# A change to a kernel

A Trainium2 kernel in Tile. Each change is traced through the code before it is run; then its result is given, and at the end why.

## The inputs

From the reference program:

~~~python
kernel_name = 'mk_adj_preln_d4_adj_256_4c0c42'
~~~

The reference program's inputs, by name, type and shape:

~~~text
x: float32 [32, 512, 256]
adj: int32 [512, 512]
L0_gnn_W: float32 [256, 256]
L0_gnn_a: float32 [512, 1]
L1_gnn_W: float32 [256, 256]
L1_gnn_a: float32 [512, 1]
L2_gnn_W: float32 [256, 256]
L2_gnn_a: float32 [4, 128]
L3_gnn_mlp1_w: float32 [256, 512]
L3_gnn_mlp1_b: float32 [512]
L3_gnn_mlp2_w: float32 [512, 256]
L3_gnn_mlp2_b: float32 [256]
L3_gnn_W_fc: float32 [512, 512]
L3_gnn_a_fc: float32 [1024, 1]
L3_gnn_W_hand: float32 [256, 256]
L3_gnn_a_hand: float32 [512, 1]
~~~

## The kernel

This version passes the check below.

~~~python
from contextlib import ExitStack
import concourse.bass as bass
import concourse.tile as tile
from concourse import mybir
from concourse.masks import make_identity
from concourse._compat import with_exitstack
FP = mybir.dt.float32
BF = mybir.dt.bfloat16
I32 = mybir.dt.int32
AF = mybir.ActivationFunctionType
OP = mybir.AluOpType
AX = mybir.AxisListType
EPS = 1.0e-5
P = 128
LIMIT = 2.0e17
NEG = -(2.0 ** 100)
@with_exitstack
def fast(ctx, tc, flag, x, adj, w0, a0, w1, a1, w2, a2, mlp1_w, mlp1_b, mlp2_w, mlp2_b,
         w_fc, a_fc, w_hand, a_hand, out):
    nc = tc.nc
    B, N, F = x.shape
    NT = N // P
    KF = F // P
    H = mlp1_w.shape[1]
    KH = H // P
    NH = a2.shape[0]
    D = F // NH
    NS = 4
    LEAD = 20
    const = ctx.enter_context(tc.tile_pool(name="const", bufs=1))
    work = ctx.enter_context(tc.tile_pool(name="work", bufs=2))
    psum = ctx.enter_context(tc.tile_pool(name="psum", bufs=1, space=bass.MemoryType.PSUM))
    def bank():
        return psum.tile([P, N], FP, tag="b", name="b", bufs=8)
    ident = const.tile([P, P], FP, name="ident")
    make_identity(nc, ident)
    neg_half = const.tile([P, NT], FP, name="neg_half")
    nc.vector.memset(neg_half, -0.5)
    minus1 = const.tile([P, 1], FP, name="minus1")
    nc.vector.memset(minus1, -1.0)
    seen = const.tile([P, 5 * B], FP, name="seen")
    def load_x(b):
        t = work.tile([P, NT, F], FP, tag="x", name="x", bufs=NS + 1)
        nc.sync.dma_start(t, x[b].rearrange("(t p) f -> p t f", p=P))
        return t
    xts = {b: load_x(b) for b in range(NS)}
    def load_a(a, alpha, name):
        ft = a.shape[0] // (2 * P)
        t = const.tile([P, ft, 3], FP, name=name)
        for s, c in ((0, 2), (1, 0)):
            nc.sync.dma_start(
                t[:, :, c:c + 1],
                a[s * ft * P:(s + 1) * ft * P, :].rearrange("(t p) o -> p t o", p=P),
            )
        nc.vector.tensor_scalar_mul(t[:, :, 1:2], t[:, :, 0:1], alpha - 1.0)
        nc.vector.tensor_scalar_mul(t[:, :, 2:3], t[:, :, 2:3], 1.0 - alpha)
        return t
    def project(dst, block, kt, a_cols):
        ft, n = a_cols.shape[1], a_cols.shape[2]
        for k in range(kt):
            p = bank()
            for f in range(ft):
                nc.tensor.transpose(p[:, f * P:(f + 1) * P], block(k, f), ident)
            wT = work.tile([P, N], FP, tag="y", name="wT", bufs=8)
            nc.scalar.copy(wT[:, :ft * P], p[:, :ft * P])
            q = bank()
            for f in range(ft):
                nc.tensor.matmul(
                    q[:, :n], wT[:, f * P:(f + 1) * P], a_cols[:, f, :], start=(f == 0), stop=(f == ft - 1)
                )
            d = dst(k)
            nc.vector.tensor_copy(d, q[:, :n] if len(d.shape) == 2 else q[:, :n].rearrange("p (h c) -> p h c", c=3))
    def load_w(w, a, alpha, name):
        kt, cols = w.shape[0] // P, w.shape[1]
        t = const.tile([P, kt, cols + 3], FP, name=name)
        wr = w.rearrange("(k p) f -> p k f", p=P)
        for c in range(0, cols, F):
            nc.sync.dma_start(t[:, :, c + (3 if c else 0):c + (3 if c else 0) + F], wr[:, :, c:c + F])
        a_cols = load_a(a, alpha, name + "a")
        def block(k, f):
            c = f * P + (3 if f * P >= F else 0)
            return t[:, k, c:c + P]
        project(lambda k: t[:, k, F:F + 3], block, kt, a_cols)
        return t
    W0 = load_w(w0, a0, 0.2, "W0")
    adj_sb = work.tile([P, NT, N], I32, tag="w", name="adj", bufs=5)
    nc.sync.dma_start(adj_sb, adj.rearrange("(t p) j -> p t j", p=P))
    pos = work.tile([P, NT, N], FP, tag="w", name="pos", bufs=5)
    nc.vector.tensor_scalar(pos, adj_sb, 0.0, None, op0=OP.is_gt)
    own = work.tile([P, NT, N], FP, tag="w", name="own", bufs=5)
    nc.gpsimd.affine_select(
        out=own, in_=pos, pattern=[[P, NT], [-1, N]], base=0, channel_multiplier=1,
        compare_op=OP.not_equal, fill=1.0,
    )
    maskT = const.tile([P, NT, N], BF, name="maskT")
    for j in range(NT):
        p = bank()
        for t in range(NT):
            nc.tensor.transpose(p[:, t * P:(t + 1) * P], own[:, t, j * P:(j + 1) * P], ident)
        nc.scalar.copy(maskT[:, j, :], p)
    differ = const.tile([P, 2], FP, name="differ")
    nc.vector.tensor_tensor(own, own, pos, op=OP.subtract)
    nc.vector.tensor_reduce(differ[:, 0:1], own, AX.XY, OP.max)
    nc.vector.tensor_scalar(own, adj_sb, 0.0, None, op0=OP.not_equal)
    nc.vector.tensor_tensor(own, own, pos, op=OP.subtract)
    nc.vector.tensor_reduce(differ[:, 1:2], own, AX.XY, OP.max)
    W1 = load_w(w1, a1, 0.01, "W1")
    CH = D + 3
    W2 = const.tile([P, KF, NH, CH], FP, name="W2")
    raw2 = work.tile([P, KF, F], FP, tag="y2", name="raw2", bufs=4)
    nc.sync.dma_start(raw2, w2.rearrange("(k p) f -> p k f", p=P))
    nc.vector.tensor_copy(W2[:, :, :, :D], raw2.rearrange("p k (h d) -> p k h d", d=D))
    A2 = const.tile([P, KF, NH * 3], FP, name="A2")
    nc.vector.memset(A2, 0.0)
    for h in range(NH):
        t, r = divmod(h * D, P)
        for s, c in ((0, 2), (1, 0)):
            nc.sync.dma_start(
                A2[r:r + D, t, h * 3 + c:h * 3 + c + 1],
                a2[h:h + 1, s * D:(s + 1) * D].rearrange("o d -> d o"),
            )
    A2v = A2.rearrange("p k (h c) -> p (k h) c", c=3)
    nc.vector.tensor_scalar_mul(A2v[:, :, 1:2], A2v[:, :, 0:1], -0.8)
    nc.vector.tensor_scalar_mul(A2v[:, :, 2:3], A2v[:, :, 2:3], 0.8)
    project(lambda k: W2[:, k, :, D:], lambda k, f: raw2[:, k, f * P:(f + 1) * P], KF, A2)
    WM1 = const.tile([P, KF, H], FP, name="WM1")
    nc.sync.dma_start(WM1, mlp1_w.rearrange("(k p) f -> p k f", p=P))
    WFC = load_w(w_fc, a_fc, 0.2, "WFC")
    WM2 = const.tile([P, KH, F], FP, name="WM2")
    nc.sync.dma_start(WM2, mlp2_w.rearrange("(k p) f -> p k f", p=P))
    WHA = load_w(w_hand, a_hand, 0.2, "WHA")
    b1 = const.tile([P, KH], FP, name="bias1")
    b2 = const.tile([P, KF], FP, name="bias2")
    with nc.allow_non_contiguous_dma(reason="bias vectors onto partitions"):
        nc.sync.dma_start(b1, mlp1_b.rearrange("(t p) -> p t", p=P))
        nc.sync.dma_start(b2, mlp2_b.rearrange("(t p) -> p t", p=P))
    def small(shape, name):
        return work.tile([P] + shape, FP, tag=name, name=name, bufs=2 * NS)
    def norm_t(xt):
        st = small([NT, 6], "st")
        mv = small([NT, 2], "mv")
        for t in range(NT):
            nc.vector.bn_stats(st[:, t, :], xt[:, t, :])
            nc.vector.bn_aggr(mv[:, t, :], st[:, t, :])
        rs = small([NT], "rs")
        nc.gpsimd.tensor_scalar_add(rs, mv[:, :, 1], EPS)
        nc.gpsimd.tensor_tensor(rs, rs, neg_half, OP.pow)
        yield
        xn = work.tile([P, NT, F], FP, tag="xn", name="xn", bufs=3)
        for t in range(NT):
            nc.vector.tensor_scalar(
                xn[:, t, :], xt[:, t, :], mv[:, t, 0:1], rs[:, t:t + 1], op0=OP.subtract, op1=OP.mult
            )
        yield
        hT = work.tile([P, KF, N], FP, tag="hT", name="hT", bufs=3)
        for k in range(KF):
            p = bank()
            for t in range(NT):
                nc.tensor.transpose(p[:, t * P:(t + 1) * P], xn[:, t, k * P:(k + 1) * P], ident)
            nc.scalar.activation(hT[:, k, :], p, AF.Relu)
        yield
        return hT
    noted = iter(range(5 * B))
    def note(e):
        c = next(noted)
        nc.vector.tensor_reduce(seen[:, c:c + 1], e, AX.XY, OP.max)
    def values(hT, w):
        v = work.tile([P, NT, F + 3], FP, tag="v", name="v", bufs=3)
        for t in range(NT):
            ps = bank()
            for k in range(KF):
                nc.tensor.matmul(
                    ps[:, :F + 3], hT[:, k, t * P:(t + 1) * P], w[:, k, :], start=(k == 0), stop=(k == KF - 1)
                )
            nc.scalar.activation(v[:, t, F:], ps[:, F:F + 3], AF.Exp)
            pj = v[:, t, F:F + 1]
            nc.scalar.activation(v[:, t, :F], ps[:, :F], AF.Copy, scale=pj)
            if t % 2:
                yield
        note(v[:, :, F:])
        return v
    def linear_t(inT, w, bias, name):
        kt, ft = inT.shape[1], w.shape[2] // P
        o = work.tile([P, ft, N], FP, tag=name, name=name, bufs=2)
        for f in range(ft):
            p = bank()
            for k in range(kt):
                nc.tensor.matmul(p, w[:, k, f * P:(f + 1) * P], inT[:, k, :], start=(k == 0), stop=(k == kt - 1))
            nc.scalar.activation(o[:, f, :], p, AF.Relu, bias=bias[:, f:f + 1])
            yield
        return o
    def weights(r_col, t_col, masked=True):
        r = bank()
        for t in range(NT):
            nc.tensor.transpose(r[:, t * P:(t + 1) * P], r_col(t).to_broadcast([P, P]), ident)
        wt = work.tile([P, NT, N], FP, tag="w", name="w", bufs=5)
        for j in range(NT):
            if masked:
                nc.vector.scalar_tensor_tensor(
                    wt[:, j, :], r, t_col(j), maskT[:, j, :], op0=OP.max, op1=OP.mult
                )
            else:
                nc.vector.tensor_scalar(wt[:, j, :], r, t_col(j), None, op0=OP.max)
        return wt
    def pair():
        return work.tile([P, 2, F], FP, tag="y", name="y", bufs=8)
    def aggregate(p, wt, t, rhs):
        for j in range(NT):
            nc.tensor.matmul(p, wt[:, j, t * P:(t + 1) * P], rhs(j), start=(j == 0), stop=(j == NT - 1))
    def reciprocal(den):
        r = small([1], "rden") if len(den.shape) == 2 else small([NH, 1], "rden4")
        nc.vector.reciprocal(r, den)
        return r
    def plain(hT, w):
        v = yield from values(hT, w)
        wt = weights(lambda t: v[:, t, F + 2:F + 3], lambda j: v[:, j, F + 1:F + 2])
        yield
        return v, wt
    def averages(v, wt, t):
        p = bank()
        aggregate(p[:, :F + 1], wt, t, lambda j: v[:, j, :F + 1])
        return p[:, :F], reciprocal(p[:, F:F + 1])
    def add_elu(xr, r, q):
        nc.vector.scalar_tensor_tensor(r, q, 1.0, r, op0=OP.min, op1=OP.add)
        nc.vector.scalar_tensor_tensor(xr, r, -1.0, xr, op0=OP.add, op1=OP.add)
    def elu2_plus1(r, q):
        nc.vector.tensor_scalar_min(q, q, 1.0)
        nc.scalar.activation(q, q, AF.Exp, bias=minus1)
        nc.gpsimd.tensor_tensor(r, r, q, op=OP.add)
    def layer0(xt):
        v, wt = yield from plain((yield from norm_t(xt)), W0)
        for t0 in range(0, NT, 2):
            r, q = pair(), pair()
            for i in range(2):
                p, rd = averages(v, wt, t0 + i)
                nc.scalar.activation(q[:, i, :], p, AF.Exp, scale=rd)
                nc.scalar.activation(r[:, i, :], p, AF.Relu, scale=rd)
            add_elu(xt[:, t0:t0 + 2, :], r, q)
            yield
    def layer1(xt):
        v, wt = yield from plain((yield from norm_t(xt)), W1)
        for t0 in range(0, NT, 2):
            r = pair()
            for i in range(2):
                p, rd = averages(v, wt, t0 + i)
                nc.scalar.activation(r[:, i, :], p, AF.Relu, scale=rd)
            xr = xt[:, t0:t0 + 2, :]
            nc.gpsimd.tensor_tensor(xr, xr, r, op=OP.add)
            yield
    def layer2(xt):
        hT = yield from norm_t(xt)
        v = work.tile([P, NT, NH, CH], FP, tag="v2", name="v2", bufs=2)
        for t in range(NT):
            ps = bank()
            for k in range(KF):
                nc.tensor.matmul(
                    ps[:, :NH * CH], hT[:, k, t * P:(t + 1) * P], W2[:, k, :, :], start=(k == 0), stop=(k == KF - 1)
                )
            pv = ps[:, :NH * CH].rearrange("p (h c) -> p h c", c=CH)
            nc.scalar.activation(v[:, t, :, D:], pv[:, :, D:], AF.Exp)
            nc.vector.tensor_tensor(
                v[:, t, :, :D], pv[:, :, :D], v[:, t, :, D:D + 1].to_broadcast([P, NH, D]), op=OP.mult
            )
            if t % 2:
                yield
        note(v.rearrange("p t h c -> p (t h) c")[:, :, D:])
        ys = [pair(), pair()]
        for h in range(NH):
            wt = weights(lambda t: v[:, t, h, D + 2:D + 3], lambda j: v[:, j, h, D + 1:D + 2])
            yield
            p = bank()
            for t in range(NT):
                aggregate(p[:, t * (D + 1):(t + 1) * (D + 1)], wt, t, lambda j: v[:, j, h, :D + 1])
            pv = p[:, :NT * (D + 1)].rearrange("p (t c) -> p t c", c=D + 1)
            r = reciprocal(pv[:, :, D:])
            for i in range(2):
                nc.vector.tensor_tensor(
                    ys[i][:, :, h * D:(h + 1) * D], pv[:, 2 * i:2 * i + 2, :D],
                    r[:, 2 * i:2 * i + 2, :].to_broadcast([P, 2, D]), op=OP.mult
                )
            yield
        for i in range(2):
            y, q = ys[i], pair()
            nc.scalar.activation(q, y, AF.Exp)
            nc.scalar.activation(y, y, AF.Relu)
            add_elu(xt[:, 2 * i:2 * i + 2, :], y, q)
        yield
    def layer3(xt):
        oT = yield from linear_t((yield from norm_t(xt)), WM1, b1, "oT")
        v = work.tile([P, NT, H + 3], FP, tag="v3", name="v3", bufs=2)
        for t in range(NT):
            ps = [bank(), bank()]
            for c, n in ((0, F + 3), (1, F)):
                for k in range(KH):
                    nc.tensor.matmul(
                        ps[c][:, :n], oT[:, k, t * P:(t + 1) * P], WFC[:, k, c * (F + 3):c * (F + 3) + n],
                        start=(k == 0), stop=(k == KH - 1),
                    )
            nc.scalar.activation(v[:, t, F:F + 3], ps[0][:, F:F + 3], AF.Exp)
            pj = v[:, t, F:F + 1]
            for c in range(2):
                nc.scalar.activation(
                    v[:, t, c * (F + 3):c * (F + 3) + F], ps[c][:, :F], AF.Copy, scale=pj
                )
            yield
        note(v[:, :, F:F + 3])
        wt = weights(lambda t: v[:, t, F + 2:F + 3], lambda j: v[:, j, F + 1:F + 2], masked=False)
        yield
        ys = []
        for t in range(NT):
            y, q = pair(), pair()
            for c, n in ((0, F + 1), (1, F)):
                ps = bank()
                aggregate(ps[:, :n], wt, t, lambda j: v[:, j, c * (F + 3):c * (F + 3) + n])
                if c == 0:
                    rd = reciprocal(ps[:, F:F + 1])
                nc.scalar.activation(q[:, c, :], ps[:, :F], AF.Exp, scale=rd)
                nc.scalar.activation(y[:, c, :], ps[:, :F], AF.Relu, scale=rd)
            elu2_plus1(y, q)
            ys.append(y)
            yield
        for f in range(KH):
            p = bank()
            for t in range(NT):
                nc.tensor.transpose(
                    p[:, t * P:(t + 1) * P], ys[t].rearrange("p a f -> p (a f)")[:, f * P:(f + 1) * P], ident
                )
            nc.vector.scalar_tensor_tensor(oT[:, f, :], p, -1.0, oT[:, f, :], op0=OP.add, op1=OP.add)
            if f % 2:
                yield
        rT = yield from linear_t(oT, WM2, b2, "rT")
        v, wt = yield from plain(rT, WHA)
        for t0 in range(0, NT, 2):
            y, q = pair(), pair()
            for i in range(2):
                p, rd = averages(v, wt, t0 + i)
                nc.scalar.activation(q[:, i, :], p, AF.Exp, scale=rd)
                nc.scalar.activation(y[:, i, :], p, AF.Relu, scale=rd)
            elu2_plus1(y, q)
            p = bank()
            for i in range(2):
                for k in range(KF):
                    nc.tensor.transpose(
                        p[:, (i * KF + k) * P:(i * KF + k + 1) * P], rT[:, k, (t0 + i) * P:(t0 + i + 1) * P], ident
                    )
            yf = y.rearrange("p a f -> p (a f)")
            nc.vector.scalar_tensor_tensor(yf, p, -1.0, yf, op0=OP.add, op1=OP.add)
            nc.scalar.activation(y, y, AF.Relu)
            xr = xt[:, t0:t0 + 2, :]
            nc.gpsimd.tensor_tensor(xr, xr, y, op=OP.add)
            yield
    def batch(b):
        xt = xts.pop(b)
        for layer in (layer0, layer1, layer2, layer3):
            if layer is layer3 and b + NS < B:
                xts[b + NS] = load_x(b + NS)
            yield from layer(xt)
        nc.sync.dma_start(out[b].rearrange("(t p) f -> p t f", p=P), xt)
    def stream(first):
        for b in range(first, B, NS):
            yield from batch(b)
    live = []
    for i in range(NS):
        live.append(stream(i))
        if i + 1 < NS:
            for _ in range(LEAD):
                for g in live:
                    next(g)
    while live:
        for g in list(live):
            if next(g, live) is live:
                live.remove(g)
    worst = const.tile([P, 3], FP, name="worst")
    nc.vector.tensor_reduce(worst[:, 0:1], seen, AX.X, OP.max)
    nc.vector.tensor_scalar(worst[:, 0:1], worst[:, 0:1], LIMIT, None, op0=OP.is_gt)
    nc.vector.tensor_copy(worst[:, 1:3], differ)
    bad = const.tile([P, 1], FP, name="bad")
    nc.vector.tensor_reduce(bad, worst, AX.X, OP.max)
    p = bank()
    nc.tensor.transpose(p[:1, :P], bad, ident)
    one = const.tile([1, 1], FP, name="one")
    nc.vector.tensor_reduce(one, p[:1, :P], AX.X, OP.max)
    nc.vector.tensor_scalar(flag, one, 0.5, None, op0=OP.is_gt)
@with_exitstack
def general(
    ctx: ExitStack,
    tc: tile.TileContext,
    x: bass.AP,
    adj: bass.AP,
    w0: bass.AP,
    a0: bass.AP,
    w1: bass.AP,
    a1: bass.AP,
    w2: bass.AP,
    a2: bass.AP,
    mlp1_w: bass.AP,
    mlp1_b: bass.AP,
    mlp2_w: bass.AP,
    mlp2_b: bass.AP,
    w_fc: bass.AP,
    a_fc: bass.AP,
    w_hand: bass.AP,
    a_hand: bass.AP,
    out: bass.AP,
):
    nc = tc.nc
    B, N, F = x.shape
    P = 128
    NT = N // P
    KF = F // P
    H = mlp1_w.shape[1]
    KH = H // P
    NH = a2.shape[0]
    D = F // NH
    NS = 1
    const = ctx.enter_context(tc.tile_pool(name="const", bufs=1))
    work = ctx.enter_context(tc.tile_pool(name="work", bufs=2))
    psum = ctx.enter_context(tc.tile_pool(name="psum", bufs=1, space=bass.MemoryType.PSUM))
    def bank_tr():
        return psum.tile([P, NT, P], FP, tag="tr", name="tr", bufs=4)
    def bank_mm():
        return psum.tile([P, N], FP, tag="mm", name="mm", bufs=2)
    def bank_av():
        return psum.tile([P, N], FP, tag="av", name="av", bufs=2)
    ident = const.tile([P, P], FP, name="ident")
    make_identity(nc, ident)
    neg_half = const.tile([P, NT], FP, name="neg_half")
    nc.vector.memset(neg_half, -0.5)
    minus1 = const.tile([P, 1], FP, name="minus1")
    nc.vector.memset(minus1, -1.0)
    adj_sb = work.tile([P, NT, N], I32, tag="u", name="adj", bufs=4)
    nc.sync.dma_start(adj_sb, adj.rearrange("(t p) j -> p t j", p=P))
    m_pos = const.tile([P, NT, N], BF, name="m_pos")
    nc.vector.tensor_scalar(m_pos, adj_sb, 0.0, NEG, op0=OP.is_le, op1=OP.mult)
    m_nz = const.tile([P, NT, N], BF, name="m_nz")
    nc.vector.tensor_scalar(m_nz, adj_sb, 0.0, NEG, op0=OP.is_equal, op1=OP.mult)
    m_self = const.tile([P, NT, N], BF, name="m_self")
    nc.gpsimd.affine_select(
        out=m_self, in_=m_pos, pattern=[[P, NT], [-1, N]], base=0, channel_multiplier=1,
        compare_op=OP.not_equal, fill=0.0,
    )
    row_nz = const.tile([P, NT], FP, name="row_nz")
    nc.vector.tensor_reduce(row_nz, m_nz, AX.X, OP.max)
    nc.vector.tensor_scalar(row_nz, row_nz, -0.5, None, op0=OP.is_gt)
    def load_w(w, name, extra):
        kt, cols = w.shape[0] // P, w.shape[1]
        t = const.tile([P, kt, cols + extra], FP, name=name)
        nc.sync.dma_start(t[:, :, :cols], w.rearrange("(k p) f -> p k f", p=P))
        return t
    def project(dst, wt, a_cols, cols):
        kt, ft, n = wt.shape[1], cols // P, dst.shape[2]
        for k in range(kt):
            p = bank_tr()
            for f in range(ft):
                nc.tensor.transpose(p[:, f, :], wt[:, k, f * P:(f + 1) * P], ident)
            wT = work.tile([P, NT, P], FP, tag="e", name="wT", bufs=4)
            nc.scalar.copy(wT[:, :ft, :], p[:, :ft, :])
            q = bank_mm()
            for f in range(ft):
                nc.tensor.matmul(q[:, :n], wT[:, f, :], a_cols[:, f, :], start=(f == 0), stop=(f == ft - 1))
            nc.vector.tensor_copy(dst[:, k, :], q[:, :n])
    def load_a(a, name):
        ft = a.shape[0] // (2 * P)
        t = const.tile([P, ft, 2], FP, name=name)
        for s in range(2):
            nc.sync.dma_start(
                t[:, :, s:s + 1],
                a[s * ft * P:(s + 1) * ft * P, :].rearrange("(t p) o -> p t o", p=P),
            )
        return t
    W0 = load_w(w0, "W0", 2)
    project(W0[:, :, F:], W0, load_a(a0, "A0"), F)
    W1 = load_w(w1, "W1", 2)
    project(W1[:, :, F:], W1, load_a(a1, "A1"), F)
    W2 = load_w(w2, "W2", 2 * NH)
    A2 = const.tile([P, KF, 2 * NH], FP, name="A2")
    nc.vector.memset(A2, 0.0)
    for h in range(NH):
        t, r = divmod(h * D, P)
        for s in range(2):
            nc.sync.dma_start(
                A2[r:r + D, t, s * NH + h:s * NH + h + 1],
                a2[h:h + 1, s * D:(s + 1) * D].rearrange("o d -> d o"),
            )
    project(W2[:, :, F:], W2, A2, F)
    WM1 = load_w(mlp1_w, "WM1", 0)
    WFC = load_w(w_fc, "WFC", 2)
    project(WFC[:, :, H:], WFC, load_a(a_fc, "AFC"), H)
    WM2 = load_w(mlp2_w, "WM2", 0)
    WHA = load_w(w_hand, "WHA", 2)
    project(WHA[:, :, F:], WHA, load_a(a_hand, "AHA"), F)
    b1 = const.tile([P, KH], FP, name="b1")
    b2 = const.tile([P, KF], FP, name="b2")
    with nc.allow_non_contiguous_dma(reason="bias vectors onto partitions"):
        nc.sync.dma_start(b1, mlp1_b.rearrange("(t p) -> p t", p=P))
        nc.sync.dma_start(b2, mlp2_b.rearrange("(t p) -> p t", p=P))
    def small(shape, name):
        return work.tile([P] + shape, FP, tag=name, name=name, bufs=4)
    def norm_t(xt):
        st = small([NT, 6], "st")
        mv = small([NT, 2], "mv")
        for t in range(NT):
            nc.vector.bn_stats(st[:, t, :], xt[:, t, :])
            nc.vector.bn_aggr(mv[:, t, :], st[:, t, :])
        ve = small([NT], "ve")
        nc.gpsimd.tensor_scalar_add(ve, mv[:, :, 1], EPS)
        rs = small([NT], "rs")
        nc.gpsimd.tensor_tensor(rs, ve, neg_half, OP.pow)
        yield
        xn = work.tile([P, NT, F], FP, tag="xn", name="xn")
        for t in range(NT):
            nc.vector.tensor_scalar(
                xn[:, t, :], xt[:, t, :], mv[:, t, 0:1], rs[:, t:t + 1], op0=OP.subtract, op1=OP.mult
            )
        hT = work.tile([P, KF, N], FP, tag="hT", name="hT")
        for k in range(KF):
            p = bank_tr()
            for t in range(NT):
                nc.tensor.transpose(p[:, t, :], xn[:, t, k * P:(k + 1) * P], ident)
            nc.scalar.activation(hT[:, k, :], p.rearrange("p t i -> p (t i)"), AF.Relu)
        yield
        return hT
    def linear(inT, w, cols):
        kt = inT.shape[1]
        hs = work.tile([P, NT, cols], FP, tag="hs", name="hs", bufs=NS)
        for t in range(NT):
            n = min(cols, N)
            p = bank_mm()
            for k in range(kt):
                nc.tensor.matmul(
                    p[:, :n], inT[:, k, t * P:(t + 1) * P], w[:, k, :n], start=(k == 0), stop=(k == kt - 1)
                )
            if t % 2 == 0:
                nc.scalar.copy(hs[:, t, :n], p[:, :n])
            else:
                nc.vector.tensor_copy(hs[:, t, :n], p[:, :n])
            yield
        if cols > N:
            r = cols - N
            p = bank_mm()
            for t in range(NT):
                for k in range(kt):
                    nc.tensor.matmul(
                        p[:, t * r:(t + 1) * r], inT[:, k, t * P:(t + 1) * P], w[:, k, N:],
                        start=(k == 0), stop=(k == kt - 1),
                    )
            nc.vector.tensor_copy(hs[:, :, N:], p[:, :NT * r].rearrange("p (t r) -> p t r", r=r))
        return hs
    def linear_t(inT, w, bias, name):
        kt, ft = inT.shape[1], w.shape[2] // P
        o = work.tile([P, ft, N], FP, tag=name, name=name, bufs=2)
        for f in range(ft):
            p = bank_mm()
            for k in range(kt):
                nc.tensor.matmul(p, w[:, k, f * P:(f + 1) * P], inT[:, k, :], start=(k == 0), stop=(k == kt - 1))
            nc.scalar.activation(o[:, f, :], p, AF.Relu, bias=bias[:, f:f + 1])
            yield
        return o
    def logits(hs, i_col, j_col, alpha, mask):
        s_i = hs[:, :, i_col]
        p = bank_tr()
        for t in range(NT):
            nc.tensor.transpose(p[:, t, :], hs[:, t, j_col:j_col + 1].to_broadcast([P, P]), ident)
        sj = work.tile([P, N], FP, tag="sj", name="sj", bufs=3)
        nc.scalar.copy(sj, p.rearrange("p t i -> p (t i)"))
        yield
        asi = small([NT], "asi")
        nc.vector.tensor_scalar_mul(asi, s_i, alpha)
        nz = small([NT], "nz")
        nm = small([NT], "nm")
        if mask is None:
            mx = small([1], "mx1")
            nc.vector.tensor_reduce(mx, sj, AX.X, OP.max)
            nc.vector.tensor_scalar(nz, s_i, mx, -1.0, op0=OP.add, op1=OP.mult)
            rows = [sj] * NT
            u = work.tile([P, NT, N], FP, tag="u", name="w", bufs=4)
        else:
            u = work.tile([P, NT, N], FP, tag="u", name="u", bufs=4)
            for t in range(NT):
                nc.gpsimd.tensor_add(u[:, t, :], sj, mask[:, t, :])
            mx = small([NT], "mx")
            nc.vector.tensor_reduce(mx, u, AX.X, OP.max)
            nc.vector.scalar_tensor_tensor(nz, mx, -1.0, s_i, op0=OP.mult, op1=OP.subtract)
            rows = [u[:, t, :] for t in range(NT)]
        nc.vector.scalar_tensor_tensor(nm, nz, alpha, nz, op0=OP.mult, op1=OP.min)
        yield
        return rows, u, asi, nm
    def weights(hs, i_col, alpha, rows, w, asi, nm):
        den = small([NT], "den")
        for t in range(NT):
            e = work.tile([P, N], FP, tag="e", name="e", bufs=4)
            nc.scalar.activation(e, rows[t], AF.Identity, bias=asi[:, t:t + 1], scale=alpha)
            nc.vector.scalar_tensor_tensor(e, rows[t], hs[:, t, i_col:i_col + 1], e, op0=OP.add, op1=OP.max)
            nc.scalar.activation(w[:, t, :], e, AF.Exp, bias=nm[:, t:t + 1], accum_out=den[:, t:t + 1])
            if t % 2:
                yield
        rden = small([NT], "rden")
        nc.vector.reciprocal(rden, den)
        wT = work.tile([P, NT, N], FP, tag="wT", name="wT")
        for j in range(NT):
            p = bank_tr()
            for t in range(NT):
                nc.tensor.transpose(p[:, t, :], w[:, t, j * P:(j + 1) * P], ident)
            src = p.rearrange("p t i -> p (t i)")
            if j % 2 == 0:
                nc.vector.tensor_copy(wT[:, j, :], src)
            else:
                nc.scalar.copy(wT[:, j, :], src)
            if j % 2:
                yield
        return wT, rden
    def attention(hs, i_col, j_col, alpha, mask):
        lg = yield from logits(hs, i_col, j_col, alpha, mask)
        return (yield from weights(hs, i_col, alpha, *lg))
    def aggregate(p, wT, hs, t, c0, c1):
        for j in range(NT):
            nc.tensor.matmul(
                p, wT[:, j, t * P:(t + 1) * P], hs[:, j, c0:c1], start=(j == 0), stop=(j == NT - 1)
            )
    def ytile():
        return work.tile([P, N], FP, tag="y", name="y", bufs=8)
    def etile():
        return work.tile([P, N], FP, tag="el", name="el", bufs=3)
    def elu_plus1(y, twice):
        q = etile()
        nc.vector.tensor_scalar_min(q, y, 0.0)
        nc.scalar.activation(q, q, AF.Exp)
        if twice:
            nc.scalar.activation(q, q, AF.Exp, bias=minus1)
        nc.vector.scalar_tensor_tensor(y, y, 0.0, q, op0=OP.max, op1=OP.add)
    TP = N // F
    def averages(wT, rden, hs, t0):
        p = bank_av()
        for i in range(TP):
            aggregate(p[:, i * F:(i + 1) * F], wT, hs, t0 + i, 0, F)
        y = ytile()
        for i in range(TP):
            s = rden[:, t0 + i:t0 + i + 1]
            nc.vector.tensor_scalar_mul(y[:, i * F:(i + 1) * F], p[:, i * F:(i + 1) * F], s)
        return y
    def rows_of(xt, t0):
        return xt[:, t0:t0 + TP, :].rearrange("p t f -> p (t f)")
    def layer0(xt):
        hs = yield from linear((yield from norm_t(xt)), W0, F + 2)
        wT, rden = yield from attention(hs, F, F + 1, 0.2, m_self)
        for t0 in range(0, NT, TP):
            y = averages(wT, rden, hs, t0)
            elu_plus1(y, False)
            xr = rows_of(xt, t0)
            nc.vector.scalar_tensor_tensor(xr, y, -1.0, xr, op0=OP.add, op1=OP.add)
            yield
    def layer1(xt):
        hs = yield from linear((yield from norm_t(xt)), W1, F + 2)
        wT, rden = yield from attention(hs, F, F + 1, 0.01, m_nz)
        for t0 in range(0, NT, TP):
            y = averages(wT, rden, hs, t0)
            xr = rows_of(xt, t0)
            nc.vector.scalar_tensor_tensor(xr, y, 0.0, xr, op0=OP.max, op1=OP.add)
            yield
    def layer2(xt):
        hs = yield from linear((yield from norm_t(xt)), W2, F + 2 * NH)
        ys = [ytile() for _ in range(0, NT, TP)]
        ahead = yield from logits(hs, F, F + NH, 0.2, m_nz)
        for h in range(NH):
            lg = ahead
            if h + 1 < NH:
                ahead = yield from logits(hs, F + h + 1, F + NH + h + 1, 0.2, m_nz)
            wT, rden = yield from weights(hs, F + h, 0.2, *lg)
            rz = small([NT], "rz")
            nc.vector.tensor_mul(rz, rden, row_nz)
            p = bank_av()
            for t in range(NT):
                aggregate(p[:, t * D:(t + 1) * D], wT, hs, t, h * D, (h + 1) * D)
            for i, y in enumerate(ys):
                t0 = i * TP
                nc.vector.tensor_mul(
                    y.rearrange("p (t f) -> p t f", f=F)[:, :, h * D:(h + 1) * D],
                    p[:, t0 * D:(t0 + TP) * D].rearrange("p (t d) -> p t d", d=D),
                    rz[:, t0:t0 + TP].unsqueeze(2).to_broadcast([P, TP, D]),
                )
            yield
        for i, y in enumerate(ys):
            elu_plus1(y, False)
            xr = rows_of(xt, i * TP)
            nc.vector.scalar_tensor_tensor(xr, y, -1.0, xr, op0=OP.add, op1=OP.add)
            yield
    def layer3(xt):
        oT = yield from linear_t((yield from norm_t(xt)), WM1, b1, "oT")
        hs = yield from linear(oT, WFC, H + 2)
        wT, rden = yield from attention(hs, H, H + 1, 0.2, None)
        ys = []
        for t in range(NT):
            p = bank_av()
            aggregate(p, wT, hs, t, 0, H)
            y = ytile()
            nc.vector.tensor_scalar_mul(y, p, rden[:, t:t + 1])
            elu_plus1(y, True)
            ys.append(y)
            yield
        for f in range(KH):
            p = bank_tr()
            for t in range(NT):
                nc.tensor.transpose(p[:, t, :], ys[t][:, f * P:(f + 1) * P], ident)
            nc.vector.scalar_tensor_tensor(
                oT[:, f, :], p.rearrange("p t i -> p (t i)"), -1.0, oT[:, f, :], op0=OP.add, op1=OP.add
            )
        yield
        rT = yield from linear_t(oT, WM2, b2, "rT")
        hs = yield from linear(rT, WHA, F + 2)
        wT, rden = yield from attention(hs, F, F + 1, 0.2, m_pos)
        for t0 in range(0, NT, TP):
            y = averages(wT, rden, hs, t0)
            elu_plus1(y, True)
            p = bank_tr()
            pf = p.rearrange("p t i -> p (t i)")
            for i in range(TP):
                for k in range(KF):
                    nc.tensor.transpose(
                        p[:, i * KF + k, :], rT[:, k, (t0 + i) * P:(t0 + i + 1) * P], ident
                    )
            nc.vector.scalar_tensor_tensor(y, pf, -1.0, y, op0=OP.add, op1=OP.add)
            xr = rows_of(xt, t0)
            nc.vector.scalar_tensor_tensor(xr, y, 0.0, xr, op0=OP.max, op1=OP.add)
            yield
    with tc.For_i(0, B, 1) as b:
        xt = work.tile([P, NT, F], FP, tag="x", name="x", bufs=1)
        nc.sync.dma_start(xt, x[bass.ds(b, 1)].rearrange("b (t p) f -> p (b t) f", p=P))
        for layer in (layer0, layer1, layer2, layer3):
            for _ in layer(xt):
                pass
        nc.sync.dma_start(out[bass.ds(b, 1)].rearrange("b (t p) f -> p (b t) f", p=P), xt)
@with_exitstack
def kernel_body(ctx: ExitStack, tc: tile.TileContext, *args):
    nc = tc.nc
    keep = ctx.enter_context(tc.tile_pool(name="keep", bufs=1))
    flag = keep.tile([1, 1], I32, name="flag")
    fast(tc, flag, *args)
    bad = nc.values_load(flag[0:1, 0:1], min_val=0, max_val=1)
    with tc.If(bad > 0):
        general(tc, *args)
_INS = [
    "x", "adj", "L0_gnn_W", "L0_gnn_a", "L1_gnn_W", "L1_gnn_a", "L2_gnn_W", "L2_gnn_a",
    "L3_gnn_mlp1_w", "L3_gnn_mlp1_b", "L3_gnn_mlp2_w", "L3_gnn_mlp2_b",
    "L3_gnn_W_fc", "L3_gnn_a_fc", "L3_gnn_W_hand", "L3_gnn_a_hand",
]
def kernel(**inputs):
    import numpy as _np
    import concourse.bacc as _bacc
    from concourse.bass_utils import run_bass_kernel_spmd as _run
    nc = _bacc.Bacc("TRN2", target_bir_lowering=False, num_devices=1)
    arrays, args = {}, []
    for name in _INS:
        a = _np.ascontiguousarray(inputs[name])
        arrays[f"in_{name}_dram"] = a
        args.append(
            nc.dram_tensor(f"in_{name}_dram", a.shape, mybir.dt.from_np(a.dtype), kind="ExternalInput").ap()
        )
    args.append(nc.dram_tensor("out_0_dram", arrays["in_x_dram"].shape, FP, kind="ExternalOutput").ap())
    with tile.TileContext(nc) as tc:
        kernel_body(tc, *args)
    r = _run(nc, [arrays], core_ids=[0])
    return r.results[0]["out_0_dram"]
~~~

## The check

Each version is built for the chip and then run in the instruction-level simulator with its race detector on. The run must end, and the outputs must be finite and agree with the reference within bounds. A version can fail by a data race, a semaphore race, a deadlock, NaN or inf, wrong values, a read of memory that it has not written, or a refusal by the build. The simulator fills memory that was never written with NaN and refuses most reads of bytes that still belong to an earlier tile. Tile gives a tile its slot at its first write; tiles of one tag take their slots in the order in which the code first writes them, while other ready work may be reordered; a deadlock over slots is found when the kernel is built.

## Change 1, to the kernel above

~~~diff
--- before.py
+++ after.py
@@ -30,6 +30,7 @@
     const = ctx.enter_context(tc.tile_pool(name="const", bufs=1))
     work = ctx.enter_context(tc.tile_pool(name="work", bufs=2))
     psum = ctx.enter_context(tc.tile_pool(name="psum", bufs=1, space=bass.MemoryType.PSUM))
+    dram = ctx.enter_context(tc.tile_pool(name="dram", bufs=1, space=bass.MemoryType.DRAM))
     def bank():
         return psum.tile([P, N], FP, tag="b", name="b", bufs=8)
     ident = const.tile([P, P], FP, name="ident")
@@ -83,11 +84,11 @@
         project(lambda k: t[:, k, F:F + 3], block, kt, a_cols)
         return t
     W0 = load_w(w0, a0, 0.2, "W0")
-    adj_sb = work.tile([P, NT, N], I32, tag="w", name="adj", bufs=5)
+    adj_sb = work.tile([P, NT, N], I32, tag="w", name="adj", bufs=4)
     nc.sync.dma_start(adj_sb, adj.rearrange("(t p) j -> p t j", p=P))
-    pos = work.tile([P, NT, N], FP, tag="w", name="pos", bufs=5)
+    pos = work.tile([P, NT, N], FP, tag="w", name="pos", bufs=4)
     nc.vector.tensor_scalar(pos, adj_sb, 0.0, None, op0=OP.is_gt)
-    own = work.tile([P, NT, N], FP, tag="w", name="own", bufs=5)
+    own = work.tile([P, NT, N], FP, tag="w", name="own", bufs=4)
     nc.gpsimd.affine_select(
         out=own, in_=pos, pattern=[[P, NT], [-1, N]], base=0, channel_multiplier=1,
         compare_op=OP.not_equal, fill=1.0,
@@ -107,7 +108,7 @@
     W1 = load_w(w1, a1, 0.01, "W1")
     CH = D + 3
     W2 = const.tile([P, KF, NH, CH], FP, name="W2")
-    raw2 = work.tile([P, KF, F], FP, tag="y2", name="raw2", bufs=4)
+    raw2 = work.tile([P, KF, F], FP, tag="hT", name="raw2", bufs=3)
     nc.sync.dma_start(raw2, w2.rearrange("(k p) f -> p k f", p=P))
     nc.vector.tensor_copy(W2[:, :, :, :D], raw2.rearrange("p k (h d) -> p k h d", d=D))
     A2 = const.tile([P, KF, NH * 3], FP, name="A2")
@@ -189,11 +190,20 @@
             nc.scalar.activation(o[:, f, :], p, AF.Relu, bias=bias[:, f:f + 1])
             yield
         return o
-    def weights(r_col, t_col, masked=True):
-        r = bank()
-        for t in range(NT):
-            nc.tensor.transpose(r[:, t * P:(t + 1) * P], r_col(t).to_broadcast([P, P]), ident)
-        wt = work.tile([P, NT, N], FP, tag="w", name="w", bufs=5)
+    def spread(cols):
+        n = cols.shape[1]
+        row = dram.tile([n, NT, P], FP, tag=f"row{n}", name=f"row{n}", bufs=NS)
+        with nc.allow_non_contiguous_dma(reason="a column into a row"):
+            for h in range(n):
+                nc.sync.dma_start(row[h].rearrange("t p -> p t"), cols[:, h, :])
+        out = []
+        for h in range(n):
+            r = work.tile([P, N], FP, tag="r", name="r", bufs=8)
+            nc.sync.dma_start(r, row[h].rearrange("t p -> (t p)").partition_broadcast(P))
+            out.append(r)
+        return out
+    def weights(r, t_col, masked=True):
+        wt = work.tile([P, NT, N], FP, tag="w", name="w", bufs=4)
         for j in range(NT):
             if masked:
                 nc.vector.scalar_tensor_tensor(
@@ -213,7 +223,9 @@
         return r
     def plain(hT, w):
         v = yield from values(hT, w)
-        wt = weights(lambda t: v[:, t, F + 2:F + 3], lambda j: v[:, j, F + 1:F + 2])
+        r = spread(v[:, :, F + 2:F + 3].rearrange("p t o -> p o t"))
+        yield
+        wt = weights(r[0], lambda j: v[:, j, F + 1:F + 2])
         yield
         return v, wt
     def averages(v, wt, t):
@@ -264,9 +276,11 @@
             if t % 2:
                 yield
         note(v.rearrange("p t h c -> p (t h) c")[:, :, D:])
+        rows = spread(v[:, :, :, D + 2].rearrange("p t h -> p h t"))
+        yield
         ys = [pair(), pair()]
         for h in range(NH):
-            wt = weights(lambda t: v[:, t, h, D + 2:D + 3], lambda j: v[:, j, h, D + 1:D + 2])
+            wt = weights(rows[h], lambda j: v[:, j, h, D + 1:D + 2])
             yield
             p = bank()
             for t in range(NT):
@@ -304,7 +318,9 @@
                 )
             yield
         note(v[:, :, F:F + 3])
-        wt = weights(lambda t: v[:, t, F + 2:F + 3], lambda j: v[:, j, F + 1:F + 2], masked=False)
+        r = spread(v[:, :, F + 2:F + 3].rearrange("p t o -> p o t"))
+        yield
+        wt = weights(r[0], lambda j: v[:, j, F + 1:F + 2], masked=False)
         yield
         ys = []
         for t in range(NT):
~~~

### Trace

1. The hunks in order.
 - A DRAM pool `dram` is added.
 - `adj`, `pos` and `own`, tag "w", go from 5 to 4 bufs.
 - `raw2` moves from tag "y2" (4 bufs) to tag "hT" (3 bufs).
 - `weights` loses its PSUM bank and four transposes; a new `spread` writes columns to DRAM tiles `row1`/`row4` (`bufs=NS`) and reads each back as an SBUF tile of tag "r" (8 bufs). `wt` gets 4 bufs.
 - `plain`, `layer2` and `layer3` call `spread`, and each gains one `yield` before `weights`.

2. Shapes. `pair()` is [P,2,F], and layer 3 stores H columns in it, so H=2F. Two pairs cover all t, so NT=4 and N=512. The general path gives `TP = N // F`, and with F=256: KF=2, H=512, KH=4. `small([NH, 1], "rden4")` must match `pv[:, :, D:]` of [P,NT,1], so NH=4 and D=64.

3. Space per partition. "r" adds 8 x 2048 = 16384 bytes. "w" drops one slot of 4x512x4 = 8192, and "y2" drops 4 x 2048 = 8192. The net is zero. `raw2` needs 2048 bytes in an "hT" slot of 4096, so it fits.

4. Does `spread` deliver the right values? `v[:, :, F + 2:F + 3].rearrange("p t o -> p o t")` is [P,1,4], and `cols[:, 0, :]` is [P,4]. It goes to `row[0]` viewed "p t", so `row[0][t,i] = v[i,t,F+2]`. The broadcast read gives r[p, t*128+i] = v[i,t,F+2], as the removed transposes did. In layer 2, `v[:, :, :, D + 2]` is [P,4,4], and row h holds head h. The columns were written by the Exp activations before. The values agree.

5. Is the DRAM round trip ordered? The Trainium skill's DMA page says two DMAs on one queue are not ordered and a semaphore wait is needed. `row` is a pool tile written and then read under one name, so Tile places that wait. The r operand of `scalar_tensor_tensor` now lies in SBUF beside `maskT`, both starting at partition 0, so the vector engine page's quadrant hang does not arise.

6. The added yields alter the interleaving of the four streams, so the slots must be recounted. Segments up to each yield, new version:
 - Layer 0: norm 1-3, values 4-5, spread 6, weights 7, averages 8-9.
 - Layer 1: the same, at 10-18.
 - Layer 2: norm 19-21, values 22-23, spread 24, then per head weights/aggregate 25-32, final 33.
 - Layer 3: norm 34-36, `linear_t` 37-40, v 41-44, spread 45, weights 46, t loop 47-50, f loop 51-52, `linear_t` 53-54, values 55-56, spread 57, weights 58, averages 59-60.
 The period is 60. In the old code it was 8+8+14+25 = 55.

7. Phases. `LEAD = 20`, so at `while live:` the streams have advanced 60, 40, 20 and 0 segments. With period 60, streams 0 and 3 now run in lockstep, while stream 1 is 20 behind and stream 2 is 40 behind. Formerly stream 3 was 5 behind. Does stream 0 have a second batch? It takes 60 bare `next(g)` calls in the lead, and the old 55 yields would have raised StopIteration with one batch, so B is at least 5.

8. Tag "r", 8 bufs, with stream 0 at position p. At p=24 streams 0 and 3 take 4 each: 8. At p=25 stream 0 frees one, stream 2 (segment 45) takes one (8), and stream 3 frees one (7). At p=26 stream 1 (segment 6) takes one (8), then stream 2 frees one. At p=27 three weights free more. The peak is exactly 8 and no ninth is asked for.

9. Tag "w", 4 bufs. At p=27 streams 0, 3, 1 (segment 7) and 2 (segment 47) hold one each: 4, which fits. Tag "v", 3 bufs: at p=15-18 streams 0, 3 and stream 1 (55-58) make 3. Tag "hT", 3 bufs: at p=3 streams 0, 3 and stream 2 (23) make 3. "v2" and "v3" reach 2 of 2. All close.

10. Tag "y", 8 bufs. In layer 2, `ys = [pair(), pair()]` is first written in segment 26 and last read by `add_elu` in 33. In layer 3, each t of 47-50 writes q, then y; q ends at `elu2_plus1(y, q)`, but y stays in `ys` until the transposes of 51-52. Can these phases meet?
 - p=26: streams 0 and 3 take 2 each: 4 held.
 - p=27: stream 2 at 47 leaves 1 y: 5 held.
 - p=28: stream 1 at 8 takes and frees 2; stream 2 at 48 leaves a second y: 6 held.
 - p=29: stream 1 at 9 reaches 8 and returns to 6; stream 2 at 49 reaches 8 with q and y, then leaves 7.
 - p=30: stream 2 at 50 (t=3) writes q, the eighth, then y, a ninth.

11. Can any of the eight be released before that y is written?
 - The q of t=3 is read by `elu2_plus1(y, q)`, which needs this y, and its c=1 write follows.
 - The three y tiles of stream 2 are last read in 51-52. The first transposes of 51 may run, but each tile is read for f=0..3, and f's bank also holds `ys[3]`; the `oT` add waits for it. At most the transposes out of finished tiles could move ahead.

12. That last bullet needs testing: could the reads of `ys[0]` all be issued early? In 51-52, for each f, t=0..2 transposes write a bank and t=3 needs the missing y. The scheduler may reorder ready work, so four banks could hold partial transposes and free `ys[0]`. However, the release of a slot would rest on TensorE work ahead of the blocked y through four first-written "b" tiles. Tag "b" keeps code order too: the `ps` for t=3, c=1 precedes these banks, and so does stream 3's segment-30 bank. Those can be filled, since their matmuls do not need this y, but the c=0 `ps` cannot be released: its Relu activation writes the blocked y. The c=1 `ps` is likewise held. Stream 0's later banks at 32 and stream 1's banks come first as well, and stream 1's next steps eventually need more "y" slots. Two of eight banks stay stuck, so this escape is narrow.

13. The two pairs each of streams 0 and 3 are freed only in segment 33, after `y, q = ys[i], pair()`, whose q is a "y" tile later in code order than the blocked one. Those four cannot go. In the old code the 5-step shift kept the count here within 8: stream 0 ended layer 2 before stream 2's fourth y. The ninth request is thus new.

14. Forecast. Values, ordering, space and the new "r" tag hold. The leading fault is the "y" tag: nine tiles live in code order against 8 slots, caused by the yields that put streams 0 and 3 in lockstep. The build should report a deadlock over slots; the only relief is early transposes, which is unlikely.

Verdict before the run: it deadlocks (chance of passing: 10 in 100).

### Result

The version deadlocked.

~~~text
DeadlockException: Deadlock detected!
Tile x_3297 (needed by I-3298, InstDMACopy from kernel.py::45) is waiting for a slot of tag 'x' (without tag= or offset=, a tile's tag is its name) of pool 'work' (bufs=5); all of that tag's slots are held by x_1458, x_2330, x_3266, x_838, x_86.
Tile y_3962 (needed by I-3972, InstActivation from kernel.py::249) is waiting for a slot of tag 'y' (without tag= or offset=, a tile's tag is its name) of pool 'work' (bufs=8); all of that tag's slots are held by y_3741, y_3742, y_3799, y_3830, y_3851, y_3915, y_3936, y_3963.
Tile b_4081 (needed by I-4082, InstMatmult from kernel.py::341) is waiting for a slot of tag 'b' (without tag= or offset=, a tile's tag is its name) of pool 'psum' (bufs=8); all of that tag's slots are held by b_3964, b_3973, b_3986, b_3995, b_4007, b_4016, b_4062, b_4071.
If the tiles on a line above must be live at the same time, raise bufs= for their tag or give some of them another tag.
  line 775, in kernel: with tile.TileContext(nc) as tc:
~~~

## Trying a fix

Step 7's lockstep is the fault, but it bites at p=49, later than step 10's p=30. Layer 0's Relu needs y_3962. Stream 1 holds y_3741, y_3742; stream 0 y_3799, y_3851, y_3936; stream 3 y_3830, y_3915; stream 2's own q is y_3963. The three added yields must go.

~~~diff
--- before.py
+++ after.py
@@ -225,5 +225,4 @@
         v = yield from values(hT, w)
         r = spread(v[:, :, F + 2:F + 3].rearrange("p t o -> p o t"))
-        yield
         wt = weights(r[0], lambda j: v[:, j, F + 1:F + 2])
         yield
@@ -278,5 +277,4 @@
         note(v.rearrange("p t h c -> p (t h) c")[:, :, D:])
         rows = spread(v[:, :, :, D + 2].rearrange("p t h -> p h t"))
-        yield
         ys = [pair(), pair()]
         for h in range(NH):
@@ -320,5 +318,4 @@
         note(v[:, :, F:F + 3])
         r = spread(v[:, :, F + 2:F + 3].rearrange("p t o -> p o t"))
-        yield
         wt = weights(r[0], lambda j: v[:, j, F + 1:F + 2], masked=False)
         yield
~~~

The period returns to 55, with streams 0 and 3 five segments apart, and the code-order peak of "y" is 8 of 8. Each stream holds at most one "w" tile, so 4 slots suffice. Tag "r" stays below 8, because layer 2's groups of four are staggered. The space total is unchanged. The remaining risk is a fault in the DRAM round trip that the deadlock kept from running. Chance of passing: 86 in 100.

The patched version passed the check.

The run confirms that the build's deadlock over slots is gone and that the DRAM round trip gives values within bounds; the patched version was not run on a chip. The patch cures the fault: the period is 55 again, and "y" peaks at 8 of 8 in code order. It gives up the round of other streams' work between `spread` and `weights`. `LEAD = 20` is another place to mend the phase, untested.

## Why change 1 failed

The rule, from the check above, is that tiles of one tag are first written in code order. A tile that finds no free slot therefore holds back every later one of its tag. Here the layer-3 `y` tiles free only through the `for f in range(KH):` transposes, whose first bank waits behind 8 held ones, which closes the cycle. Before the change, stream 3 trailed stream 0 by 5 segments, so their `t` loops did not overlap.

On a chip. The build stops while the instructions are being ordered, so no program exists and nothing reaches a chip.

The trace in hindsight. Right tag and right lockstep, but a different tile from the one reported. Steps 6 and 7 decided it: period 60, streams 0 and 3 in step.

Step 12 "this escape is narrow" and step 14 "unlikely" are false of the case in step 10: none of that case's tiles is among the reported holders, so the ninth `y` there evidently got its slot, likely because early transposes freed `ys[0]`. The reported stop is some 19 rounds later. There the ninth tile is layer 0's `r`, and all 8 banks are stuck. The message names none of step 9's tags. `x`, which the trace never counted, is likely stream 3's prefetch waiting for a running batch to end; the patched version passes with its 5 slots unchanged.

To carry over. When added yields change the period of interleaved streams, recount each shared tag over the whole period, for every stream, and count whether the PSUM banks that would free its tiles are held behind the blocked tile.
